# A change to a kernel

A Trainium2 kernel in raw Bass. Each change is traced through the code before it is run; then its result is given, and at the end why.

## The inputs

From the reference program:

~~~python
kernel_name = 'mk_decoder_preln_d1_seqx_r8_6490e1'
~~~

The reference program's inputs, by name, type and shape:

~~~text
x: float32 [16, 128, 256]
ctx_512: float32 [16, 128, 64]
L0_attn_Wr: float32 [256, 256]
L0_attn_br: float32 [256]
L0_attn_Wk: float32 [256, 256]
L0_attn_bk: float32 [256]
L0_attn_Wv: float32 [256, 256]
L0_attn_bv: float32 [256]
L0_attn_Wg: float32 [256, 256]
L0_attn_bg: float32 [256]
L0_attn_Wo: float32 [256, 256]
L0_attn_bo: float32 [256]
L0_attn_ln_g: float32 [256]
L0_attn_ln_b: float32 [256]
L0_attn_maa_k: float32 [256]
L0_attn_maa_v: float32 [256]
L0_attn_maa_r: float32 [256]
L0_attn_maa_g: float32 [256]
L0_attn_time_decay: float32 [32]
L0_attn_time_faaaa: float32 [32]
L0_xattn_Wq: float32 [256, 256]
L0_xattn_Wkv_expand: float32 [512, 64]
L0_xattn_Wout: float32 [256, 256]
L0_ffn_router_w: float32 [8, 256]
L0_ffn_w_gate: float32 [8, 256, 176]
L0_ffn_w_up: float32 [8, 256, 176]
L0_ffn_w_down: float32 [8, 176, 256]
L0_ffn_sw_gate: float32 [256, 704]
L0_ffn_sw_up: float32 [256, 704]
L0_ffn_sw_down: float32 [704, 256]
L0_ffn_shared_gate_w: float32 [256]
~~~

## The kernel

This version passes the check below. Parts that the changes do not touch are left out, as marked.

~~~python
from contextlib import ExitStack
import concourse.bass as bass
from concourse import mybir
F32 = mybir.dt.float32
F32R = mybir.dt.float32r
BF16 = mybir.dt.bfloat16
I32 = mybir.dt.int32
ALU = mybir.AluOpType
ACT = mybir.ActivationFunctionType
AX = mybir.AxisListType.X
P = 128
NEG = -1.0e30
def decoder_layer(nc, x, ctx_in, Wr, br, Wk, bk, Wv, bv, Wg, bg, Wo, bo, ln_g, ln_b,
                  maa_k, maa_v, maa_r, maa_g, time_decay, time_faaaa, Wq, Wkv, Wout,
                  router_w, w_gate, w_up, w_down, sw_gate, sw_up, sw_down, shared_gate_w, out):
    B, T, C = x.shape
    H = time_decay.shape[0]
    N = C // H
    L = ctx_in.shape[2]
    XH = 16
    XD = C // XH
    E, _, I = w_gate.shape
    SI = sw_gate.shape[1]
    KC = C // P
    GB = 4
    NG = B // GB
    GT = GB * T
    HT = GT // 2
    NR = E * I
    NF = NR + SI
    FB = -(-NF // P)
    FP = FB * P
# ... lines 33 to 38 left out
    with es:
# ... lines 40 to 45 left out
        def sem(name):
            return es.enter_context(nc.semaphore(name))
        ident = sb("ident", [P, P], F32)
        identb = sb("identb", [P, P], BF16)
        wA = sb("wA", [P, 4, KC, C], F32)
        wO = sb("wO", [P, KC, C], F32)
        wX = sb("wX", [P, 2, KC, C], F32)
# ... lines 53 to 55 left out
        wGl, rawG = sb_with_view("wGl", "rawG", [P, KC, FP])
        wUl, rawU = sb_with_view("wUl", "rawU", [P, KC, FP])
        wDl, rawD = sb_with_view("wDl", "rawD", [P, FB, C])
        wDh, rawS = sb_with_view("wDh", "rawS", [P, FB, C])
        wRh = sb("wRh", [P, KC, E + 2], F32R)
        wRl = sb("wRl", [P, KC, E + 2], F32R)
        maskS = sb("maskS", [P, P], BF16)
        selc = sb("selc", [P, XH], BF16)
        onesp = sb("onesp", [P, 2, 2 * XD], F32)
        decay = sb("decay", [P, H, P], F32)
        bvB = sb("bvB", [P, C], F32)
        boB = sb("boB", [P, C], F32)
        cols = sb("cols", [P, 9, KC], F32)
        BR, BK, BG, LNG, LNB, MR, MK, MV, MG = range(9)
        mhalf = sb("mhalf", [P, GB], F32)
        rev = sb("rev", [P, E], F32)
        headvar = sb("headvar", [P, KC, H], F32)
        headsel = sb("headsel", [P, KC, P], F32)
        mcol = sb("mcol", [P, 4], F32)
        xcol = sb("xcol", [P, 2], F32)
        xTf, pexB = sb_with_view("xTf", "pexB", [P, 2, KC, GT])
# ... lines 77 to 89 left out
        A = sb("A", [P, 10240], F32)
# ... lines 91 to 96 left out
        VW = 4 * N
        vpad = A[:, 4096:5120].rearrange("p (s n) -> p s n", s=2)
# ... lines 99 to 105 left out
        xvp = A[:, R2 + 2048:R2 + 4096].rearrange("p (b h n) -> p b h n", b=GB, h=XH)
# ... lines 107 to 115 left out
        xT1 = A[:, 1024:2048].rearrange("p (k n) -> p k n", k=KC)
        qT = A[:, 5120:6144].rearrange("p (m t) -> p m t", m=KC)
# ... lines 118 to 123 stand in the diff
            return pex2 if g == 0 and b % 2 else pex
# ... lines 125 to 127 left out
        S = sb("S", [P, 400], F32)
# ... lines 129 to 140 left out
        td = S[:, 320:320 + H]
        tf = S[:, 352:352 + H]
        dist = A[:, R2 + 3656:R2 + 3656 + P]
        v_mean = A[:, R2 + 3784:R2 + 3784 + KC * H].rearrange("p (k h) -> p k h", k=KC)
        v_sum = A[:, R2 + 3848:R2 + 3848 + KC * H].rearrange("p (k h) -> p k h", k=KC)
        b_mean = A[:, R2 + 3912:R2 + 3912 + H]
        cwD = nc.dram_tensor("cw_rows", (NG, E + 1, GT), F32, kind="Internal").ap()
        PSB = es.enter_context(nc.psum_tensor("bank", [P, 8, 512], F32))
        PS = [PSB[:, i, :] for i in range(8)]
        row_in = sem("row_in")
        decay_in = sem("decay_in")
        edge_in = sem("edge_in")
        bias_in = sem("bias_in")
        w_in = [sem(f"w_in{n}") for n in range(9)]
        f_in = sem("f_in")
        ident_made = sem("ident_made")
        consts = sem("consts")
        pads = sem("pads")
        rw_zero = sem("rw_zero")
        w_tp = sem("w_tp")
        w_taken = sem("w_taken")
        v_centred = sem("v_centred")
        router_lo = sem("router_lo")
        head_step = sem("head_step")
        mask_cols = sem("mask_cols")
# ... lines 166 to 175 stand in the diff
        xres_in = sem("xres_in")
# ... lines 177 to 197 left out
        y_part = sem("y_part")
# ... lines 199 to 209 left out
        xvp_zero = sem("xvp_zero")
# ... lines 211 to 251 left out
        out_done = sem("out_done")
# ... lines 253 to 268 stand in the diff
            return n + 1 if n < W_V else n
        wd = w_down.rearrange("e i h -> (e i) h")
        RB = NR // P
        SB = SI // P
        FW = [(wGh, wGl, rawG, 0), (wGh, wGl, rawG, 1), (wUh, wUl, rawU, 0), (wUh, wUl, rawU, 1)]
        FD = [(0, 6), (6, RB), (RB, RB + SB)]
        NFW = len(FW) + len(FD) + 1
        def split_part(n, pool_side):
            if n < 4:
                hi, lo, raw, k = FW[n]
                w = slice(FCUT, NF) if pool_side else slice(0, FCUT)
                return hi[:, k, w], lo[:, k, w], raw[:, k, w]
            if n < 7:
                j0, j1 = FD[n - 4]
                cut = j0 + 2 * (j1 - j0) // 3
                w = slice(cut, j1) if pool_side else slice(j0, cut)
                return wDh[:, w, :], wDl[:, w, :], rawD[:, w, :]
            return wDh[0:64, FB - 1, :], wDl[0:64, FB - 1, :], rawD[0:64, FB - 1, :]
        FCUT = 2 * NF // 3
        def split_hi(n):
            if n < 4:
                hi, lo, raw, k = FW[n]
                return hi[:, k, 0:NF], raw[:, k, 0:NF]
            if n < 7:
                j0, j1 = FD[n - 4]
                return wDh[:, j0:j1, :], rawD[:, j0:j1, :]
            return wDh[0:64, FB - 1, :], rawD[0:64, FB - 1, :]
        F_LANDED = [32, 64, 96, 128, 144, 160, 176, 192]
        def expert_rows(j):
            cuts = sorted({j * P, min((j + 1) * P, NF)} | {n * I for n in range(1, E + 1) if j * P < n * I < (j + 1) * P})
            return [(a - j * P, b - j * P, min(a // I, E)) for a, b in zip(cuts, cuts[1:])]
        def cw_bank(g):
            return 6 if g + 1 < NG else 1
        CW_DMAS = [len(expert_rows(n % FB)) for n in range(FN)]
# ... lines 303 to 305 left out
        POINTS = ["n0", "n1", "n2", "n3", "n4", "n5"] + [f"x{b}{p}" for b in range(GB) for p in "abc"] + ["y0", "r0", "r1"]
        COUNT = dict(n0=1, n1=2, n2=3, n3=2, n4=2, n5=2, y0=1, r0=3, r1=1)
# ... lines 308 to 310 left out
        LAST = dict(COUNT, n2=2, n5=1, r0=5)
        assert sum(COUNT.values()) == sum(LAST.values()) == TICKS
        def ticks_at(g, point):
# ... lines 314 to 323 stand in the diff
            sp.dma_start(td, time_decay.partition_broadcast(P)).then_inc(decay_in, 16)
            for n, v in ((MR, maa_r), (MK, maa_k), (MV, maa_v), (MG, maa_g), (BR, br), (BK, bk), (BG, bg)):
                with nc.allow_non_contiguous_dma(reason="256 values"):
# ... lines 327 to 341 stand in the diff
                for k in range(KC):
                    ks = slice(k * P, (k + 1) * P)
                    sp.dma_start(raw[:, k, 0:NR].rearrange("p (e i) -> p e i", e=E), we[:, ks, :].rearrange("e p i -> p e i")).then_inc(f_in, 16)
                    sp.dma_start(raw[:, k, NR:NF], ws[ks, :]).then_inc(f_in, 16)
            for (j0, j1), src in zip(FD, (wd, wd, sw_down)):
                s0 = (j0 - (RB if j0 >= RB else 0)) * P
                sp.dma_start(rawD[:, j0:j1, :], src[s0:s0 + (j1 - j0) * P, :].rearrange("(j p) c -> p j c", p=P)).then_inc(f_in, 16)
            sp.dma_start(rawD[0:64, FB - 1, :], sw_down[SB * P:SI, :]).then_inc(f_in, 16)
            def ffn_tick(f, n):
                c = f * FN + n
                if n < FN:
                    if c >= CWS:
                        sp.wait_ge(h_scaled, c - CWS + 1)
                    for a, b, e in expert_rows(n % FB):
                        hs = slice((n // FB) * HT, (n // FB + 1) * HT)
                        sp.dma_start(cwb[a:b, c % CWS, :], cwD[f, e, hs].partition_broadcast(b - a)).then_inc(cwb_in[c % CWS], 16)
                for half, when in ((0, FB + 8), (1, TICKS - 1)):
                    if n == when:
                        sp.wait_ge(x3_ready, f * 2 + half + 1)
                        bs = slice(f * GB + 2 * half, f * GB + 2 * half + 2)
                        sp.dma_start(out[bs].rearrange("b t c -> t b c"), res[:, f % 2, 2 * half:2 * half + 2, :]).then_inc(out_done, 16)
            def point(g, name):
                if g:
                    for n in ticks_at(g, name):
                        ffn_tick(g - 1, n)
# ... lines 367 to 391 left out
        def _(pool):
            done = [0]
            def made(ins):
                done[0] += 1
                ins.then_inc(consts, 1)
                pool.wait_ge(consts, done[0])
            made(pool.memset(ident[:], 0.0))
            made(pool.affine_select(out=ident[:], in_=ident[:], compare_op=ALU.not_equal, fill=1.0, base=0,
                                    pattern=[[-1, P]], channel_multiplier=1))
            pool.sem_inc(ident_made, 1)
            pool.iota(dist, pattern=[[1, P]], base=-1, channel_multiplier=-1,
                      allow_small_or_imprecise_dtypes=True).then_inc(dist_made, 1)
            pool.wait_ge(dist_made, 1)
            pool.tensor_scalar(dist, dist, 0.0, None, ALU.max).then_inc(dist_made, 1)
            made(pool.memset(mhalf[:], -0.5))
            made(pool.memset(headvar[:], 1.0 / N))
# ... lines 408 to 414 stand in the diff
                pool.tensor_scalar(ve[:, i, :], mv[:, i, :, 1], LN_EPS, None, ALU.add).then_inc(ln_var[s], 1)
# ... lines 416 to 418 left out
            def zero_edge(g):
                if g:
# ... lines 421 to 431 stand in the diff
                    pool.wait_ge(r_ready, g * 2 + m + 1)
                if u == 0:
                    pool.wait_ge(mask_cols, 1)
                    if g:
                        pool.wait_ge(xn_turned[2], g * 4)
                if u >= 2:
# ... lines 438 to 474 stand in the diff
                    pool.wait_ge(h_hi, c + 1)
                    pool.tensor_tensor(hT[:, c % 2, 1, :], hb[:, c % 2, :], hT[:, c % 2, 0, :].bitcast(F32),
                                       ALU.subtract).then_inc(h_lo, 1)
                if n < FN:
                    c = f * FN + n
# ... lines 480 to 504 stand in the diff
                point(g, "n3")
                point(g, "n4")
                point(g, "n5")
                for b in range(GB):
# ... lines 509 to 512 left out
                    for i in range(4):
                        pool.wait_ge(p_exp, g * 16 + 4 * b + i + 1)
                        e3 = weights_of(g, b)[:, i, :].rearrange("p (h t) -> p h t", h=4)
                        pool.affine_select(out=e3, in_=e3, compare_op=ALU.is_ge, fill=0.0, base=0,
                                           pattern=[[0, 4], [1, T]], channel_multiplier=-1).then_inc(p_ready, 1)
# ... lines 518 to 526 left out
                if g + 1 < NG:
                    receptance(g + 1, 0)
                    receptance(g + 1, 1)
            for n in range(TICKS):
                ffn_tick(NG - 1, n)
# ... lines 532 to 539 stand in the diff
                act.wait_ge(w_tp, n + 1)
                act.activation(dst, PS[W_BANK[n]][:, :].rearrange("p (i o) -> p i o", i=KC), ACT.Copy).then_inc(w_taken, 1)
            take_weight(0, wA[:, 0])
            take_weight(1, wA[:, 1])
            take_weight(3, wA[:, 3])
            def mixed_input(g):
                act.wait_ge(xn_turned[0], g * 4 + 4)
                act.wait_ge(edge_zero, g + 1)
                act.activation(xnT[:, 0, :, 1:T + 1], PS[2][:, :].rearrange("p (b t) -> p b t", b=GB), ACT.Copy).then_inc(xnT_act, 1)
            def take_rk(g):
# ... lines 550 to 554 left out
                for m in range(2):
                    act.wait_ge(proj_done, g * 8 + 2 + m + 1)
                    act.activation(kT[:, m, :], PS[3 + m][:, :], ACT.Identity, bias=cols[:, BK, m:m + 1]).then_inc(k_ready, 1)
            def take_g(g):
                for m in range(2):
                    act.wait_ge(proj_done, g * 8 + 6 + m + 1)
                    act.activation(gact[:, m, :], PS[4 if m == 0 else 2][:, :], ACT.Silu, bias=cols[:, BG, m:m + 1]).then_inc(g_ready, 1)
            def pad_v(g, u):
                half, b = u // 4, u % 4
# ... lines 564 to 570 stand in the diff
                               vt[:, b, half * P:(half + 1) * P].rearrange("p (h n) -> p h n", n=N), ACT.Copy).then_inc(vpad_ready, 1)
            def take_y(g, e):
                act.wait_ge(y_part, g * 8 + 2 * (e + 1))
                if e:
                    act.wait_ge(var_done, g * 4 + e)
                act.activation(y_part_of(e), PS[4][:, 0:QT], ACT.Copy).then_inc(y_copied, 1)
                act.activation(y_sq, PS[4][:, 0:QT], ACT.Square).then_inc(y_squared, 1)
            def ffn_tick(f, n):
                if 1 <= n <= FN:
# ... lines 580 to 583 left out
                    act.activation(hT[:, c % 2, 0, :], hb[:, c % 2, :], ACT.Copy).then_inc(h_hi, 1)
                if n < FN:
                    c = f * FN + n
                    act.wait_ge(gu_ready, c + 1)
# ... lines 588 to 618 stand in the diff
                for e in range(3):
# ... lines 620 to 625 stand in the diff
                point(g, "n0")
                act.wait_ge(kp_ready, g * 4 + 4)
                if g == 0:
                    act.wait_ge(mask_cols, 2)
                for m in range(2):
                    for w in range(2):
                        act.activation(kbd[:, m, w, :].rearrange("p (q e t) -> p e q t", q=2, e=2),
                                       PSB[:, 1:3, m * HT:(m + 1) * HT].rearrange("p e (q t) -> p e q t", q=2), ACT.Copy,
                                       scale=xcol[:, w:w + 1]).then_inc(kbd_ready, 1)
# ... lines 635 to 683 left out
                if g + 1 < NG:
                    take_g(g + 1)
                act.wait_ge(cw_turned, g + 1)
                act.activation(cwT, PS[cw_bank(g)][0:E + 1, :], ACT.Copy).then_inc(cwT_ready, 1)
# ... lines 688 to 690 left out
        def _(pe):
# ... lines 692 to 697 stand in the diff
                        last = nc.tensor.transpose(bank[:, o * P:(o + 1) * P], kv_raw[:, o].rearrange("p d l -> p (d l)"), ident[:])
                elif n == W_RT:
                    for k in range(KC):
                        last = nc.tensor.transpose(bank[:, k * (E + 2):(k + 1) * (E + 2)], rw_raw[:, k * P:(k + 1) * P],
                                                   ident[0:E + 2, 0:E + 2])
                else:
# ... lines 704 to 710 stand in the diff
                    pe.wait_ge(xn_ready[s], g * 4 + b + 1)
# ... lines 712 to 717 stand in the diff
                    n = 2 * i + m
                    bank = PS[RING[n % 3]]
                    if n == 0 and g:
                        pe.wait_ge(yT_ready, g * 4)
                    elif n == 3 or n == 4:
                        pe.wait_ge(r_ready, g * 2 + n - 2)
                    elif n == 5 or n == 6:
# ... lines 725 to 755 left out
            def down(f, n):
# ... lines 757 to 761 left out
                for b in range(2):
# ... lines 763 to 766 left out
                    last = mm(o, lo[:, t], wDh[:, j, :], start=False, stop=j == FB - 1, skip_group_check=True)
# ... lines 768 to 773 left out
            def point(g, name):
                if g:
# ... lines 776 to 794 stand in the diff
                    if u == 0:
                        if g == 0:
                            pe.wait_ge(w_taken, taken_by_act(8))
# ... lines 798 to 850 left out
                for m in range(2):
                    for e in range(2):
                        rows = slice(L * e, L * e + L)
                        mm(PS[1 + e][:, m * HT:(m + 1) * HT], wK[rows, m * P:(m + 1) * P], cT[rows, :], start=m == 0, stop=True,
                           skip_group_check=True).then_inc(kp_ready, 1)
                for q in range(2):
                    for e in range(2):
                        rows = slice(L * e, L * e + L)
                        last = mm(PS[3 if e == 0 else 0][:, q * C:(q + 1) * C], cT[rows, q * T:(q + 1) * T], wK[rows, C:2 * C],
                                  start=q == 0, stop=True, skip_group_check=True)
# ... lines 861 to 866 stand in the diff
                for m in range(2):
                    for b in range(GB):
                        rows = slice(32 * b, 32 * b + 32)
                        last = mm(PS[b][:, m * P:(m + 1) * P], headsel[rows, m, :], gn_y[rows, :], start=True, stop=True,
# ... lines 871 to 876 stand in the diff
                            if q == 0:
                                pe.wait_ge(*ready[k])
                            for b in range(2):
                                t = slice((2 * q + b) * T, (2 * q + b + 1) * T)
                                last = mm(PS[banks[q]][:, b * C:(b + 1) * C], src[:, k, t], w[:, k, :], start=k == 0 and b == 0,
# ... lines 882 to 887 stand in the diff
                point(g, "n5")
                pe.wait_ge(xT1_act, g + 1)
                pe.wait_ge(xT1_dve, g + 1)
                for m in range(2):
                    if m == 1:
                        pe.wait_ge(x1_ready, g * 2 + 1)
                    for k in range(KC):
                        last = mm(PS[3 + m][:, :], wX[:, 0, k, m * P:(m + 1) * P], xT1[:, k, :], start=k == 0, stop=k == 1)
# ... lines 896 to 935 left out
                def attend(b):
                    pe.wait_ge(p_ready, g * 16 + 4 * b + 4)
                    if b and g:
                        pe.wait_ge(yT_ready, g * 4 + b)
                    for m in range(2):
                        for s in range(2):
                            for w in range(2):
                                for i in range(4):
                                    v = xvp[:, b, 8 * m + 2 * i + w, :] if s == 0 else onesp[:, w, :]
                                    a = (2 * s + m) * T
                                    last = mm(PS[attend_bank(g, b)][32 * i:32 * i + 32, a:a + T], v, weights_of(g, b)[:, i, (2 * m + w) * T:(2 * m + w + 1) * T],
                                              start=w == 0, stop=w == 1, skip_group_check=True)
                    last.then_inc(o_part, 1)
                if g == 0:
                    query_scores(0)
                    query_scores(1)
                    for b in (0, 2):
                        turn_maxima(b)
                        key_scores(b)
# ... lines 955 to 964 stand in the diff
                        query_scores(b)
# ... lines 966 to 970 left out
                        attend(b)
# ... lines 972 to 1007 left out
        def _(dve):
# ... lines 1009 to 1011 left out
            def layer_stats(s, g, src):
                i = 0 if s == 0 else 1
                for b in range(GB):
                    nc.vector.bn_stats(st[:, i, b, :], src[:, b, :]).then_inc(ln_stats[s], 1)
# ... lines 1016 to 1018 left out
            def layer_apply(s, g, src, dst):
                i = 0 if s == 0 else 1
                dve.wait_ge(ln_rstd[s], g + 1)
# ... lines 1022 to 1035 stand in the diff
                dve.wait_ge(edge_zero, g + 1)
                nc.vector.tensor_copy(xnT[:, 1, :, 1:T + 1], PS[3][:, :].rearrange("p (b t) -> p b t", b=GB)).then_inc(xnT_dve, 1)
                dve.wait_ge(xnT_act, g + 1)
                tt(XX[:, 0], xnT[:, 0, :, 0:T], xnT[:, 0, :, 1:T + 1], ALU.subtract).then_inc(xx_ready, 1)
                dve.wait_ge(xnT_dve, g + 1)
                tt(XX[:, 1], xnT[:, 1, :, 0:T], xnT[:, 1, :, 1:T + 1], ALU.subtract).then_inc(xx_ready, 1)
            def mixed_input(g, c):
                i, k = c // 2, c % 2
                if c < 2:
                    dve.wait_ge(xx_ready, g * 2 + c + 1)
                if c >= 4:
                    dve.wait_ge(proj_done, g * 8 + 2 * (i - 2) + 2)
                stt(xm[:, c % 4, :].rearrange("p (b t) -> p b t", b=GB), XX[:, k], cols[:, MR + i, k:k + 1],
                    xnT[:, k, :, 1:T + 1], ALU.mult, ALU.add).then_inc(xm_ready, 1)
            def take_v(g):
                for q in range(2):
                    dve.wait_ge(proj_done, g * 8 + 4 + q + 1)
# ... lines 1053 to 1102 stand in the diff
            def ffn_tick(f, n):
                if n - 3 in (FB - 1, FN - 1):
                    half = (n - 3) // FB
                    dve.wait_ge(down_done, f * FN + (half + 1) * FB)
                    r = res[:, f % 2, 2 * half:2 * half + 2, :]
                    tt(r, pair(PS[7]), r, ALU.add).then_inc(x3_ready, 1)
                if n < FN:
                    c = f * FN + n
                    dve.wait_ge(silu_done, c + 1)
                    tt(hb[:, c % 2, :], hb[:, c % 2, :], PS[5 + c % 2][:, HT:GT], ALU.mult).then_inc(gu_used, 1)
            def point(g, name):
# ... lines 1114 to 1130 stand in the diff
                    if u >= 2 and i == 0:
                        dve.wait_ge(y_part, g * 8 + u - 1)
                    tt(att[:, (u % 2) * 4 + i, :].rearrange("p (j t) -> p j t", j=4),
                       PS[SCORE_BANKS[(4 * u + i) % 7]][:, :].rearrange("p (j t) -> p j t", j=4),
                       decay[:, first:first + 4, :], ALU.mult).then_inc(pt_ready, 1)
# ... lines 1136 to 1143 stand in the diff
                        dve.wait_ge(s_ready, g * 32 + 32)
                        ins = ts(gn_var, PS[4][:, 2 * P:3 * P], GN_EPS, None, ALU.add)
                    else:
                        dve.wait_ge(gn_step, g * GN_STEPS + n)
                        n -= 1
                        if n == 0:
                            ins = tt(gn_var, PS[4][:, 3 * P:4 * P], gn_var, ALU.add)
# ... lines 1151 to 1208 left out
                def attended(b):
                    dve.wait_ge(o_part, g * 4 + b + 1)
                    if b:
                        dve.wait_ge(yT_ready, g * 4 + b)
                    nc.vector.reciprocal(rec, PS[attend_bank(g, b)][:, 2 * P:4 * P]).then_inc(rec_ready, 1)
                    dve.wait_ge(rec_ready, g * 4 + b + 1)
                    tt(yT[:, :, b * T:(b + 1) * T], PS[attend_bank(g, b)][:, 0:2 * P].rearrange("p (m t) -> p m t", m=KC),
                       rec.rearrange("p (m t) -> p m t", m=KC), ALU.mult).then_inc(yT_ready, 1)
                if g == 0:
                    maxima(0)
                    maxima(1)
                    dve.wait_ge(x_in, 16 * (g + 2))
# ... lines 1221 to 1233 stand in the diff
                    for b in range(GB):
# ... lines 1235 to 1320 left out
~~~

## The check

Each version is built for the chip and then run in the instruction-level simulator with its race detector on. The run must end, and the outputs must be finite and agree with the reference within bounds. A version can fail by a data race, a semaphore race, a deadlock, NaN or inf, wrong values, a read of memory that it has not written, or a refusal by the build. The simulator fills memory that was never written with NaN and refuses most reads of bytes that still belong to an earlier tile. The race detector takes semaphore waits and drains, with what follows from them, as order. Queue order serves between TensorE's matmuls and transposes, except in the row-tile case below; on another engine it does not order a compute instruction's write after an earlier compute instruction's read, whatever the distance. It also counts as data races, when nothing orders them, two engines on one PSUM bank and 32-partition quadrant, reads included; two matmuls from different row tiles of one tiling mode into one bank and quadrant; and two Pool instructions in which different Q7 cores both read or both write the same 16 partitions, the cores being counted from each operand's start partition. A wait on an engine's compute instruction covers its earlier compute instructions. Most reads of SBUF or PSUM bytes last written under another tensor's name are refused, padding included.

## Change 1, to the kernel above

~~~diff
--- before.py
+++ after.py
@@ -118,6 +118,7 @@
         pex = A[:, 0:2048].rearrange("p (i n) -> p i n", i=4)
         yT = gact
         pex2 = pexB[:].rearrange("p z k n -> p (z k) n")
+        bonus = pexB[:].rearrange("p z k n -> p (z k n)").rearrange("p (h t) -> p h t", h=H // 2)
         def score_base(g, b):
             return 4 * (b % 2) if g == 0 else 0
         def weights_of(g, b):
@@ -166,10 +167,11 @@
         dist_made = sem("dist_made")
         td_exp = sem("td_exp")
         td_neg = sem("td_neg")
-        decay_arg = sem("decay_arg")
         decay_exp = sem("decay_exp")
         decay_cut = sem("decay_cut")
-        decay_ready = sem("decay_ready")
+        decay_low = sem("decay_low")
+        decay_high = sem("decay_high")
+        bonus_made = sem("bonus_made")
         f_hi = sem("f_hi")
         f_lo = [sem("f_lo_dve"), sem("f_lo_pool")]
         x_in = sem("x_in")
@@ -253,16 +255,17 @@
         R_EXP = 14
         R_STEPS = 20
         GN_STEPS = 13
-        CONSTS = 2 + 1 + 3 + 1 + 3 * GB + 2 + 2 + E + 9 + 3
+        HEADVAR_MADE = 2 + 1 + 3
+        CONSTS = HEADVAR_MADE + 1 + 3 * GB + 2 + 2 + E + 9 + 3
         block = es.enter_context(nc.Block())
-        sq = [Wr, Wk, Wv, Wg, None, Wo, Wq, Wout, None]
-        W_V, W_KV, W_RT = 2, 4, 8
+        sq = [Wr, Wk, Wv, Wg, Wo, Wq, Wout]
+        W_V, W_O, W_Q, W_OUT, W_KV, W_RT = 2, 4, 5, 6, 7, 8
         sq_raw = [rawS[:].rearrange("p j c -> p (j c)")[:, n * 512:(n + 1) * 512].rearrange("p (o i) -> p o i", o=KC) for n in range(7)]
-        raw_of = {0: 0, 1: 1, 2: 2, 3: 3, 5: 4, 6: 5, 7: 6}
         flatS = rawS[:].rearrange("p j c -> p (j c)")
         kv_raw = flatS[:, 3584:4096].rearrange("p (o d l) -> p o d l", o=4, d=2)
         rw_raw = flatS[0:E + 2, 4096:4096 + C]
-        W_BANK = [0, 1, 5, 6, 7, 0, 1, 5, 6]
+        W_BANK = [0, 1, 5, 6, 7, 0, 1, 6, 7]
+        W_SINCE = {W_Q: 0, W_OUT: 1, W_KV: 3, W_RT: W_O}
         W_EARLY = 4
         SCORE_BANKS = [0, 1, 2, 3, 5, 6, 7]
         def taken_by_act(n):
@@ -314,10 +317,9 @@
             count = LAST if g == NG - 1 else COUNT
             first = sum(count[p] for p in POINTS[:POINTS.index(point)])
             return range(first, first + count[point])
-        PIECES = ["n0", "n2", "n3", "n5", "x0a", "x0b", "x2a", "x2b"]
-        assert len(PIECES) == NFW
-        def piece_at(point):
-            return PIECES.index(point) if point in PIECES else None
+        HIGH_AT = dict(n1=(3, 4), n2=(5, 6, 7))
+        LOW_AT = dict(n2=(0,), n3=(1,), n5=(2, 3), x0a=(4, 5), x2a=(6, 7))
+        LOW_POOL_AT = dict(n5=(3,), x1c=(4,), x3c=(5, 6))
         @block.sync
         def _(sp):
             sp.dma_start(tokx, x[0:GB].rearrange("b t c -> t b c")).then_inc(x_in, 16)
@@ -327,15 +329,15 @@
                     sp.dma_start(cols[:, n, :], v.rearrange("(k p) -> p k", p=P)).then_inc(row_in, 16)
             sp.dma_start(tf, time_faaaa.partition_broadcast(P)).then_inc(row_in, 16)
             sp.dma_start(bvB[:], bv.partition_broadcast(P)).then_inc(bias_in, 16)
-            for n, v in ((LNG, ln_g), (LNB, ln_b)):
-                with nc.allow_non_contiguous_dma(reason="256 values"):
-                    sp.dma_start(cols[:, n, :], v.rearrange("(k p) -> p k", p=P)).then_inc(edge_in, 16)
-            sp.dma_start(boB[:], bo.partition_broadcast(P)).then_inc(edge_in, 16)
             for d in range(2):
                 sp.dma_start(kv_raw[:, :, d, :], Wkv.rearrange("(o p) l -> p o l", p=P)).then_inc(w_in[W_KV], 16)
             sp.wait_ge(rw_zero, 1)
             sp.dma_start(rw_raw[0:E, :], router_w).then_inc(w_in[W_RT], 16)
             sp.dma_start(rw_raw[E:E + 1, :], shared_gate_w.unsqueeze(0)).then_inc(w_in[W_RT], 16)
+            for n, v in ((LNG, ln_g), (LNB, ln_b)):
+                with nc.allow_non_contiguous_dma(reason="256 values"):
+                    sp.dma_start(cols[:, n, :], v.rearrange("(k p) -> p k", p=P)).then_inc(edge_in, 16)
+            sp.dma_start(boB[:], bo.partition_broadcast(P)).then_inc(edge_in, 16)
             for n in range(W_EARLY):
                 sp.wait_ge(w_in[n], 16)
             for raw, we, ws in ((rawG, w_gate, sw_gate), (rawU, w_up, sw_up)):
@@ -408,7 +410,20 @@
             for base, sign in ((0, 1), (N - 1, -1)):
                 made(pool.affine_select(out=headvar[:], in_=headvar[:], compare_op=ALU.is_ge, fill=0.0, base=base,
                                         pattern=[[sign * P, KC], [-sign * N, H]], channel_multiplier=sign))
-            headvar_made = done[0]
+            assert done[0] == HEADVAR_MADE, done[0]
+            made(pool.memset(vpad, 0.0))
+            VPAD_MADE = done[0]
+            made(pool.memset(identb[:], 0.0))
+            made(pool.affine_select(out=identb[:], in_=identb[:], compare_op=ALU.not_equal, fill=1.0, base=0,
+                                    pattern=[[-1, P]], channel_multiplier=1))
+            made(pool.memset(maskS[:], 0.0))
+            made(pool.affine_select(out=maskS[:], in_=maskS[:], compare_op=ALU.is_ge, fill=NEG, base=0,
+                                    pattern=[[-1, P]], channel_multiplier=1))
+            made(pool.memset(onesp[:], 0.0))
+            for w in range(2):
+                made(pool.memset(onesp[:, w, XD * w:XD * w + XD], 1.0))
+            for n in range(E):
+                made(pool.memset(rev[:, n:n + 1], float(E - n)))
             def layer_rstd(s, g):
                 i = 0 if s == 0 else 1
                 pool.wait_ge(ln_mean[s], g * 4 + 4)
@@ -421,11 +436,6 @@
                     pool.wait_ge(o_part, g * 4)
                 pool.memset(xnT[:, :, :, 0:1], 0.0).then_inc(edge_zero, 1)
             zero_edge(0)
-            made(pool.memset(vpad, 0.0))
-            for hs in (slice(0, H // 2), slice(H // 2, H)):
-                pool.wait_ge(decay_exp, 1 + hs.start // (H // 2))
-                pool.affine_select(out=decay[:, hs, :], in_=decay[:, hs, :], compare_op=ALU.is_gt, fill=0.0, base=0,
-                                   pattern=[[0, H // 2], [1, P]], channel_multiplier=-1).then_inc(decay_cut, 1)
             def receptance(g, u):
                 m, b = u // 4, u % 4
                 if b == 0:
@@ -438,37 +448,33 @@
                     pool.wait_ge(s_ready, g * 32 + 4 * (u - 1))
                 pool.tensor_tensor(rbd[:, u % 2, :, :], rT[:, m, b * T:(b + 1) * T].unsqueeze(1).to_broadcast([P, 4, T]),
                                    mcol[:].unsqueeze(2).to_broadcast([P, 4, T]), ALU.mult).then_inc(rbd_ready, 1)
-            receptance(0, 0)
-            receptance(0, 1)
             for b in range(GB):
                 rows = headsel[32 * b:32 * b + 32]
                 made(pool.memset(rows, 1.0))
                 for base, sign in ((0, 1), (N - 1, -1)):
                     made(pool.affine_select(out=rows, in_=rows, compare_op=ALU.is_ge, fill=0.0, base=base,
                                             pattern=[[sign * P, KC], [sign, P]], channel_multiplier=-sign * N))
-            made(pool.memset(identb[:], 0.0))
-            made(pool.affine_select(out=identb[:], in_=identb[:], compare_op=ALU.not_equal, fill=1.0, base=0,
-                                    pattern=[[-1, P]], channel_multiplier=1))
-            made(pool.memset(maskS[:], 0.0))
-            made(pool.affine_select(out=maskS[:], in_=maskS[:], compare_op=ALU.is_ge, fill=NEG, base=0,
-                                    pattern=[[-1, P]], channel_multiplier=1))
-            for n in range(E):
-                made(pool.memset(rev[:, n:n + 1], float(E - n)))
             made(pool.memset(selc[:], 0.0))
             for base in range(0, -P, -XH):
                 made(pool.affine_select(out=selc[:], in_=selc[:], compare_op=ALU.not_equal, fill=1.0, base=base,
                                         pattern=[[-1, XH]], channel_multiplier=1))
-            made(pool.memset(onesp[:], 0.0))
-            for w in range(2):
-                made(pool.memset(onesp[:, w, XD * w:XD * w + XD], 1.0))
             assert done[0] == CONSTS, done[0]
+            def decay_cut_half(n):
+                hs = slice(n * H // 2, (n + 1) * H // 2)
+                pool.wait_ge(decay_exp, n + 1)
+                pool.affine_select(out=decay[:, hs, :], in_=decay[:, hs, :], compare_op=ALU.is_gt, fill=0.0, base=0,
+                                   pattern=[[0, H // 2], [1, P]], channel_multiplier=-1).then_inc(decay_cut, 1)
+            def diagonal(n):
+                hs = slice(H // 2 + n * H // 4, H // 2 + (n + 1) * H // 4)
+                pool.tensor_tensor(decay[:, hs, :], decay[:, hs, :], bonus[:, n * H // 4:(n + 1) * H // 4, :], ALU.add).then_inc(decay_high, 1)
+            decay_cut_half(0)
+            receptance(0, 0)
+            receptance(0, 1)
+            decay_cut_half(1)
+            pool.wait_ge(decay_cut, 2)
+            pool.wait_ge(bonus_made, 2)
             for t in (wGh, wGl, wUh, wUl):
                 pool.memset(t[:, :, NF:FP].bitcast(F32), 0.0).then_inc(pads, 1)
-            pool.wait_ge(pads, 4)
-            pool.wait_ge(w_tp, 9)
-            for t in (wDh, wDl):
-                pool.memset(t[64:P, FB - 1, :].bitcast(F32), 0.0).then_inc(pads, 1)
-            pool.wait_ge(pads, 6)
             def ffn_tick(f, n):
                 if 1 <= n <= FN:
                     c = f * FN + n - 1
@@ -480,25 +486,38 @@
                     pool.wait_ge(gu_used, c + 1)
                     pool.wait_ge(cwb_in[c % CWS], cwb_landed(f, n))
                     pool.tensor_tensor(hb[:, c % 2, :], hb[:, c % 2, :], cwb[:, c % CWS, :], ALU.mult).then_inc(h_scaled, 1)
+            def split_low(n):
+                pool.wait_ge(f_hi, n + 1)
+                hi, lo, raw = split_part(n, True)
+                pool.tensor_tensor(lo, raw, hi.bitcast(F32), ALU.subtract).then_inc(f_lo[1], 1)
             def point(g, name):
                 if g:
                     for n in ticks_at(g, name):
                         ffn_tick(g - 1, n)
-                elif piece_at(name) is not None and piece_at(name) < NFW - 1:
-                    n = piece_at(name)
-                    pool.wait_ge(f_hi, n + 1)
-                    hi, lo, raw = split_part(n, True)
-                    pool.tensor_tensor(lo, raw, hi.bitcast(F32), ALU.subtract).then_inc(f_lo[1], 1)
+                else:
+                    for n in LOW_POOL_AT.get(name, ()):
+                        split_low(n)
             for g in range(NG):
                 for u in range(2, 8):
                     receptance(g, u)
-                pool.wait_ge(y_part, g * 8 + 8)
-                pool.memset(xvp, 0.0).then_inc(xvp_zero, 1)
-                point(g, "n0")
+                    if g == 0 and u == 2:
+                        diagonal(0)
+                    elif g == 0 and u == 3:
+                        diagonal(1)
+                    elif g == 0 and u >= 5:
+                        split_low(u - 5)
                 if g == 0:
                     pool.wait_ge(edge_in, 48)
                 pool.wait_ge(xres_in, g * 16 + 16)
                 pool.tensor_tensor(res[:, g % 2], res[:, g % 2], boB[:].unsqueeze(1).to_broadcast([P, GB, C]), ALU.add).then_inc(xbo_ready, 1)
+                pool.wait_ge(y_part, g * 8 + 8)
+                pool.memset(xvp, 0.0).then_inc(xvp_zero, 1)
+                if g == 0:
+                    pool.wait_ge(w_tp, 9)
+                    for t in (wDh, wDl):
+                        pool.memset(t[64:P, FB - 1, :].bitcast(F32), 0.0).then_inc(pads, 1)
+                    pool.wait_ge(pads, 6)
+                point(g, "n0")
                 point(g, "n1")
                 point(g, "n2")
                 layer_rstd(1, g)
@@ -532,8 +551,7 @@
         @block.scalar
         def _(act):
             for n, src in enumerate(sq):
-                if src is not None:
-                    act.dma_start(sq_raw[raw_of[n]], src.rearrange("(o p) i -> p o i", p=P)).then_inc(w_in[n], 16)
+                act.dma_start(sq_raw[n], src.rearrange("(o p) i -> p o i", p=P)).then_inc(w_in[n], 16)
             act.wait_ge(decay_in, 16)
             act.activation(td, td, ACT.Exp).then_inc(td_exp, 1)
             def take_weight(n, dst):
@@ -564,7 +582,7 @@
                 if u == 0:
                     act.wait_ge(v_ready, g * 2 + 2)
                     if g == 0:
-                        act.wait_ge(consts, 2 + 4 + 1)
+                        act.wait_ge(consts, HEADVAR_MADE + 1)
                 if u >= 2:
                     act.wait_ge(y_part, g * 8 + u - 1)
                 act.activation(vpad[:, u % 2, :].rearrange("p (h n) -> p h n", n=VW)[:, :, 0:N],
@@ -588,31 +606,46 @@
                     if c >= 2:
                         act.wait_ge(h_lo, c - 1)
                     act.activation(hb[:, c % 2, :], PS[5 + c % 2][:, 0:HT], ACT.Silu).then_inc(silu_done, 1)
+            def split_high(n):
+                act.wait_ge(f_in, F_LANDED[n])
+                if n == 4:
+                    act.wait_ge(w_tp, 9)
+                hi, raw = split_hi(n)
+                act.activation(hi, raw, ACT.Copy).then_inc(f_hi, 1)
             def point(g, name):
                 if g:
                     for n in ticks_at(g, name):
                         ffn_tick(g - 1, n)
-                elif piece_at(name) is not None:
-                    n = piece_at(name)
-                    act.wait_ge(f_in, F_LANDED[n])
-                    if n == 4:
-                        act.wait_ge(w_tp, 9)
-                    hi, raw = split_hi(n)
-                    act.activation(hi, raw, ACT.Copy).then_inc(f_hi, 1)
+                else:
+                    for n in HIGH_AT.get(name, ()):
+                        split_high(n)
+            def decay_powers(n):
+                if n == 0:
+                    act.wait_ge(td_neg, 1)
+                    act.wait_ge(dist_made, 2)
+                for h in range(n * H // 2, (n + 1) * H // 2):
+                    last = act.activation(decay[:, h, :], dist, ACT.Exp, scale=td[:, h:h + 1])
+                last.then_inc(decay_exp, 1)
+            def bonus_half(n):
+                if n == 0:
+                    act.wait_ge(row_in, 16 * 8)
+                for h in range(n * H // 4, (n + 1) * H // 4):
+                    last = act.activation(bonus[:, h, :], ident[:], ACT.Copy, scale=tf[:, H // 2 + h:H // 2 + h + 1])
+                last.then_inc(bonus_made, 1)
+            bonus_half(0)
             mixed_input(0)
-            for n in range(2):
-                act.wait_ge(decay_arg, n + 1)
-                hs = slice(n * H // 2, (n + 1) * H // 2)
-                act.activation(decay[:, hs, :], decay[:, hs, :], ACT.Exp).then_inc(decay_exp, 1)
+            take_weight(W_O, wO[:])
+            take_weight(W_Q, wX[:, 0])
+            take_weight(W_OUT, wX[:, 1])
+            decay_powers(0)
             take_rk(0)
-            take_g(0)
+            decay_powers(1)
+            bonus_half(1)
             act.wait_ge(w_tp, W_KV + 1)
             act.activation(wK[:], PS[W_BANK[W_KV]][:, :], ACT.Copy).then_inc(w_taken, 1)
-            take_weight(5, wO[:])
-            take_weight(6, wX[:, 0])
-            take_weight(7, wX[:, 1])
             act.wait_ge(w_tp, W_RT + 1)
             act.activation(wRh[:], PS[W_BANK[W_RT]][:, 0:KC * (E + 2)].rearrange("p (k e) -> p k e", k=KC), ACT.Copy).then_inc(w_taken, 1)
+            take_g(0)
             for g in range(NG):
                 pad_v(g, 0)
                 pad_v(g, 1)
@@ -620,6 +653,8 @@
                     pad_v(g, 2 * e + 2)
                     pad_v(g, 2 * e + 3)
                     take_y(g, e)
+                    if g == 0:
+                        split_high(e)
                 take_y(g, 3)
                 act.wait_ge(ctx_turned, g + 1)
                 act.activation(cT, PS[0][:, 0:HT], ACT.Copy).then_inc(cT_ready, 1)
@@ -692,6 +727,8 @@
             mm = nc.tensor.matmul
             def turn_weight(n):
                 pe.wait_ge(w_in[n], 32 if n in (W_KV, W_RT) else 16)
+                if n in W_SINCE:
+                    pe.wait_ge(w_taken, taken_by_act(W_SINCE[n]))
                 bank = PS[W_BANK[n]]
                 if n == W_KV:
                     for o in range(4):
@@ -704,7 +741,7 @@
                     for i in range(KC):
                         for o in range(KC):
                             last = nc.tensor.transpose(bank[:, i * C + o * P:i * C + (o + 1) * P],
-                                                       sq_raw[raw_of[n]][:, o, i * P:(i + 1) * P], ident[:])
+                                                       sq_raw[n][:, o, i * P:(i + 1) * P], ident[:])
                 last.then_inc(w_tp, 1)
             def turn_norm(s, g, src, bank):
                 for b in range(GB):
@@ -712,6 +749,12 @@
                     for k in range(KC):
                         last = nc.tensor.transpose(PS[bank + k][:, b * T:(b + 1) * T], src[:, b, k * P:(k + 1) * P], ident[:])
                     last.then_inc(xn_turned[s], 1)
+            def idle_product(n, bank, early=False):
+                for _ in range(n):
+                    if early:
+                        mm(PS[bank][:, 0:P], ident[:], ident[:], start=True, stop=True)
+                    else:
+                        mm(PS[bank][:, :], identb[:], identb[:].unsqueeze(1).to_broadcast([P, 4, P]), start=True, stop=True)
             RING = [4, 2, 3]
             def project(g, i):
                 for m in range(2):
@@ -776,19 +819,21 @@
                     for n in ticks_at(g, name):
                         ffn_tick(g - 1, n)
             pe.wait_ge(ident_made, 1)
+            idle_product(8, 7, True)
             for n in range(W_EARLY):
                 turn_weight(n)
+            idle_product(5, 7, True)
             turn_norm(0, 0, tokx, 2)
-            pe.wait_ge(w_taken, taken_by_act(W_EARLY - 1))
+            for n in range(W_EARLY, W_KV):
+                turn_weight(n)
+            idle_product(5, 4, True)
             project(0, 0)
             project(0, 1)
+            turn_weight(W_KV)
+            turn_weight(W_RT)
             pe.wait_ge(v_centred, 1)
             project(0, 2)
             project(0, 3)
-            for n in range(W_EARLY, 9):
-                if n == 8:
-                    pe.wait_ge(w_taken, 3)
-                turn_weight(n)
             for g in range(NG):
                 def scores(u):
                     m, t = u // 4, slice((u % 4) * T, (u % 4 + 1) * T)
@@ -861,6 +906,9 @@
                         if q == 1:
                             last.then_inc(vp_ready, 1)
                 point(g, "n1")
+                if g == 0:
+                    pe.wait_ge(consts, CONSTS)
+                    idle_product(10, 7)
                 pe.wait_ge(kbd_ready, g * 4 + 4)
                 pe.wait_ge(xvp_ready, g * 4 + 4)
                 pe.wait_ge(gn_step, g * GN_STEPS + GN_STEPS)
@@ -871,6 +919,8 @@
                                   skip_group_check=True)
                     last.then_inc(rstd_spread, 1)
                 point(g, "n2")
+                if g == 0:
+                    idle_product(6, 7)
                 def out_projection(src, ready, w, banks, done):
                     for q in range(2):
                         for k in range(KC):
@@ -882,6 +932,8 @@
                                           stop=k == 1, skip_group_check=True)
                         last.then_inc(done, 1)
                 out_projection(gact, [(y_gated, g * 2 + 1), (y_gated, g * 2 + 2)], wO, (4, 0), wo_ready)
+                if g == 0:
+                    idle_product(22, 7)
                 point(g, "n3")
                 point(g, "n4")
                 turn_norm(1, g, tok1, 1)
@@ -955,10 +1007,9 @@
                         turn_maxima(b + 1)
                         key_scores(b + 1)
                         attend(b)
+                        attend(b + 1)
                         if b == 0:
                             query_scores(2)
-                        attend(b + 1)
-                        if b == 0:
                             query_scores(3)
                 else:
                     for b in range(GB):
@@ -1022,14 +1073,16 @@
                 for b in range(GB):
                     ts(dst[:, b, :], src[:, b, :], mv[:, i, b, 0:1], rstd[:, i, b:b + 1], ALU.subtract, ALU.mult).then_inc(xn_ready[s], 1)
             nc.vector.memset(rw_raw, 0.0).then_inc(rw_zero, 1)
+            dve.wait_ge(consts, HEADVAR_MADE)
+            nc.vector.tensor_reduce(mcol[:], headvar[:, 0, 0:P // N].rearrange("p (q j) -> p j q", j=4), AX, ALU.add).then_inc(head_step, 1)
+            dve.wait_ge(head_step, 1)
+            ts(mcol[:], mcol[:], float(N), None, ALU.mult).then_inc(mask_cols, 1)
+            dve.wait_ge(mask_cols, 1)
+            nc.vector.tensor_reduce(xcol[:], mcol[:].rearrange("p (w j) -> p w j", w=2), AX, ALU.add).then_inc(mask_cols, 1)
             dve.wait_ge(td_exp, 1)
             ts(td, td, 1.0e30, -1.0, ALU.min, ALU.mult).then_inc(td_neg, 1)
             dve.wait_ge(x_in, 16)
             layer_stats(0, 0, tokx)
-            def decay_args(n):
-                hs = slice(n * H // 2, (n + 1) * H // 2)
-                tt(decay[:, hs, :], dist.unsqueeze(1).to_broadcast([P, H // 2, P]), td[:, hs].unsqueeze(2).to_broadcast([P, H // 2, P]),
-                   ALU.mult).then_inc(decay_arg, 1)
             layer_apply(0, 0, tokx, tokx)
             def input_differences(g):
                 dve.wait_ge(xn_turned[0], g * 4 + 4)
@@ -1053,50 +1106,38 @@
                     if q == 0:
                         dve.wait_ge(xm_ready, g * 8 + 8)
                         if g == 0:
-                            dve.wait_ge(head_step, 5)
+                            dve.wait_ge(head_step, 6)
                     tt(vt[:, 2 * q:2 * q + 2, :], pair(PS[2 if q == 0 else 3]), bvB[:].unsqueeze(1).to_broadcast([P, 2, C]),
                        ALU.add).then_inc(v_ready, 1)
-            def decay_diagonal(n):
-                dve.wait_ge(decay_cut, n + 1)
-                for h in range(n * H // 2, (n + 1) * H // 2):
-                    stt(decay[:, h, :], ident[:], tf[:, h:h + 1], decay[:, h, :], ALU.mult, ALU.add).then_inc(decay_ready, 1)
             input_differences(0)
             dve.wait_ge(row_in, 16 * 8)
             for c in range(4):
                 mixed_input(0, c)
-            dve.wait_ge(td_neg, 1)
-            dve.wait_ge(dist_made, 2)
-            decay_args(0)
             dve.wait_ge(w_tp, W_V + 1)
             by_head = PS[W_BANK[W_V]][:, :].rearrange("p (k h n) -> p k h n", k=KC, n=N)
             nc.vector.tensor_reduce(v_sum, by_head, AX, ALU.add).then_inc(head_step, 1)
-            dve.wait_ge(head_step, 1)
+            dve.wait_ge(head_step, 2)
             ts(v_mean, v_sum, 1.0 / N, None, ALU.mult).then_inc(head_step, 1)
-            dve.wait_ge(head_step, 2)
+            dve.wait_ge(head_step, 3)
             for k in range(KC):
                 ins = tt(wA[:, 2, k, :].rearrange("p (h n) -> p h n", n=N), by_head[:, k],
                          v_mean[:, k, :].unsqueeze(2).to_broadcast([P, H, N]), ALU.subtract)
             ins.then_inc(v_centred, 1)
+            mixed_input(0, 4)
+            mixed_input(0, 5)
             dve.wait_ge(bias_in, 16)
             bv_head = bvB[:].rearrange("p (h n) -> p h n", n=N)
             nc.vector.tensor_reduce(b_mean, bv_head, AX, ALU.add).then_inc(head_step, 1)
-            dve.wait_ge(head_step, 3)
+            dve.wait_ge(head_step, 4)
             ts(b_mean, b_mean, 1.0 / N, None, ALU.mult).then_inc(head_step, 1)
-            dve.wait_ge(head_step, 4)
+            dve.wait_ge(head_step, 5)
             tt(bv_head, bv_head, b_mean.unsqueeze(2).to_broadcast([P, H, N]), ALU.subtract).then_inc(head_step, 1)
-            mixed_input(0, 4)
-            mixed_input(0, 5)
-            decay_args(1)
             mixed_input(0, 6)
             mixed_input(0, 7)
-            decay_diagonal(0)
+            dve.wait_ge(decay_cut, 1)
+            for h in range(H // 2):
+                stt(decay[:, h, :], ident[:], tf[:, h:h + 1], decay[:, h, :], ALU.mult, ALU.add).then_inc(decay_low, 1)
             take_v(0)
-            dve.wait_ge(consts, 2 + 1 + 3)
-            nc.vector.tensor_reduce(mcol[:], headvar[:, 0, 0:P // N].rearrange("p (q j) -> p j q", j=4), AX, ALU.add).then_inc(head_step, 1)
-            dve.wait_ge(head_step, 6)
-            ts(mcol[:], mcol[:], float(N), None, ALU.mult).then_inc(mask_cols, 1)
-            dve.wait_ge(mask_cols, 1)
-            nc.vector.tensor_reduce(xcol[:], mcol[:].rearrange("p (w j) -> p w j", w=2), AX, ALU.add).then_inc(mask_cols, 1)
             dve.wait_ge(w_taken, taken_by_act(W_RT))
             tt(wRl[:], PS[W_BANK[W_RT]][:, 0:KC * (E + 2)].rearrange("p (k e) -> p k e", k=KC), wRh[:].bitcast(F32),
                ALU.subtract).then_inc(router_lo, 1)
@@ -1114,17 +1155,17 @@
                 if g:
                     for n in ticks_at(g, name):
                         ffn_tick(g - 1, n)
-                elif piece_at(name) is not None:
-                    n = piece_at(name)
-                    dve.wait_ge(f_hi, n + 1)
-                    hi, lo, raw = split_part(n, False)
-                    tt(lo, raw, hi.bitcast(F32), ALU.subtract).then_inc(f_lo[0], 1)
+                else:
+                    for n in LOW_AT.get(name, ()):
+                        dve.wait_ge(f_hi, n + 1)
+                        hi, lo, raw = split_part(n, False)
+                        tt(lo, raw, hi.bitcast(F32), ALU.subtract).then_inc(f_lo[0], 1)
             for g in range(NG):
                 X = res[:, g % 2]
                 def weigh(u, i):
                     first = 16 * (u // 4) + 4 * i
                     if g == 0 and i == 0 and u % 4 == 0:
-                        dve.wait_ge(decay_ready, (u // 4 + 1) * H // 2)
+                        dve.wait_ge(*((decay_low, H // 2) if u == 0 else (decay_high, 2)))
                     if u == 1 and i == 2 and g:
                         dve.wait_ge(cw_out, 16 * g)
                     dve.wait_ge(s_ready, g * 32 + 4 * u + i + 1)
@@ -1136,8 +1177,6 @@
                 for u in range(8):
                     for i in range(4):
                         weigh(u, i)
-                    if g == 0 and u == 1:
-                        decay_diagonal(1)
                 def norm_step(n):
                     if n == 0:
                         dve.wait_ge(var_done, g * 4 + 4)
@@ -1221,13 +1260,11 @@
                     layer_stats(0, g + 1, tokx)
                     point(g, "x0a")
                     attended(0)
+                    attended(1)
                     maxima(2)
-                    attended(1)
                     maxima(3)
                     layer_apply(0, g + 1, tokx, tokx)
-                    point(g, "x0b")
                     point(g, "x2a")
-                    point(g, "x2b")
                     attended(2)
                     attended(3)
                 else:
~~~

### Trace

**Step 1. Hunks in order.**
- `bonus`: a view of pexB, 16 heads × 128 when H = 32.
- Semaphores: `decay_arg` and `decay_ready` go; `decay_low`, `decay_high`, `bonus_made` come.
- HEADVAR_MADE = 6; CONSTS is regrouped. `sq` is packed to seven entries; W_O..W_RT become 4..8; W_BANK ends 6, 7; W_SINCE is new.
- PIECES becomes HIGH_AT, LOW_AT and LOW_POOL_AT.
- SP: the three `edge_in` DMAs move after the Wkv and router DMAs.
- Pool: constants move ahead of the first norm; the decay cuts are split around `receptance`; `diagonal` is new; the pads for wDh/wDl, `xbo_ready` and `split_low` move.
- ACT: dense weight copies, `decay_powers`, `bonus_half`, `split_high`, and a later `take_g`.
- PE: weight order, waits, `idle_product`, and the order of attends and query scores.
- DVE: mask columns first, `head_step` renumbered, low diagonal only, attended order.

**Step 2. Constants.** Is the count still right? ident 2, mhalf 1, headvar 1+2 give 6, which meets `assert done[0] == HEADVAR_MADE`. Then vpad 1 (the 7th), identb 2, maskS 2, onesp 3, rev E, headsel 4·3 = 12, selc 1+8 = 9. The total is 35+E, and CONSTS = 6+1+12+2+2+E+9+3 = 35+E. `act.wait_ge(consts, HEADVAR_MADE + 1)` is exactly the vpad memset. `made` waits after each instruction, so every count is one instruction.

**Step 3. Head steps.** The mcol reduction makes 1, v_sum 2, v_mean 3, b_mean 4, its scaling 5, bvB 6. The waits read 1, 2, 3, 4, 5, and `take_v` waits 6. mcol reads headvar behind consts 6. mask_cols 1 is the scaled mcol and 2 is xcol. The same-engine reads after writes all have waits; the Trainium skill's VectorE page says that the DRAIN does not make such a read safe.

**Step 4. Weight banks.** Turns run 0,1,2,3 into banks 0,1,5,6; then 4,5,6 into 7,0,1; then KV into 6 and RT into 7. `taken_by_act` gives 0→1, 1→2, 3→3, 4→4, up to 8→8. ACT takes 0,1,3,4,5,6,KV,RT, which is those counts in order. W_Q (bank 0) waits 1, W_OUT (bank 1) waits 2, KV (bank 6) waits 3, RT (bank 7) waits 4. Every overwritten bank has been drained.

**Step 5. Removed PE wait.** `pe.wait_ge(w_taken, taken_by_act(W_EARLY - 1))` guarded the weight reads of `project`. Can project(0,0) and (0,1) read wA too early? W_OUT's wait for 2 covers wA[0] and wA[1]. wA[3] for project(0,3) is covered by KV's wait for 3. wA[2] is covered by v_centred, which also means DVE is done with bank 5. All reads remain ordered.

**Step 6. Router bank.** wRl reads bank 7 on DVE behind w_taken 8, so ACT's read of it is over. Scores reach bank 7 at flat index 6 (u=1, i=2), where the old bank 6 was index 5 (u=1, i=1). The PE wait on router_lo, if it stands in `scores`, is left out. Nothing printed shows it depending on the bank number, so this stays a residual risk.

**Step 7. Decay.** dist_made 2 and td_neg 1 precede the Exp with `scale=td[:, h:h + 1]`, a legal pointer scale. n=0 covers heads 0..15 and n=1 heads 16..31; the last Exp of each increments decay_exp, and a wait on it covers the earlier ones. Pool cuts half n behind n+1. DVE adds heads 0..15 behind decay_cut 1 and makes decay_low 16 = H//2. Pool adds 16..23 and 24..31 behind decay_cut 2 and bonus_made 2, making decay_high 2. `weigh` uses heads 0..15 for u<4 and waits decay_high at u=4. The value is the same sum: exp(dist·td), cut, plus ident·tf.

**Step 8. bonus.** Is ident ready for ACT? bonus_half(0) follows take_weight(0), whose w_tp came after PE's ident_made. tf is covered by row_in 128, which is eight DMAs. h = 0..7 and 8..15 use tf 16..31. Both the write and the read go through pexB, so no foreign name is read. Pool's reads end before its receptance(0,4), and the later users of these bytes (pex2, xTf) come after the y_part chain that needs decay_high.

**Step 9. dist lifetime.** dist is now read by ACT until decay_powers(1), while Pool may already write rbd 0 and 1 and DVE may run take_v. xvp covers dist, but its memset is after decay_exp 2 in Pool's waits. The layouts of rbd, vt and att are left out. That is an open risk, with no printed overlap.

**Step 10. Start-up cycle.** Pool blocks on decay_exp 1. ACT reaches it after xn_turned 4, edge_zero 1 and w_tp 7. PE reaches w_tp 7 with w_taken 1 and 2 and xn_ready, and edge_zero is earlier in Pool. take_rk needs projections 0 and 1, which need DVE's mixed inputs and r_ready only. DVE's decay_cut 1 precedes take_v and needs only decay_powers(0). decay_powers(1) and bonus_half(1) follow take_rk, and take_g follows wRh, whose w_tp 9 comes before project(0,2). No cycle appears.

**Step 11. FFN splits.** ACT high parts: 0,1,2 in the y loop, 3,4 at n1, 5,6,7 at n2, ascending, so f_hi n+1 is exact. DVE low: 0,1,2,3,4,5,6,7. Pool low: 0,1,2,3,4,5,6; part 7 has no Pool share, as before. Pool's split_low(0) after receptance 5 needs f_hi 1, which follows take_y(0,0) and y_part 2. split_low(1) before receptance 7 needs y_part 4. split_low(2) needs y_part 6, and receptance 7 is already issued by then. None of these needs a later receptance. Pads: four early, two behind w_tp 9, and the wait for 6 is met. Rows 64..127 are disjoint from the split of rows 0..63, and the memset of wDh over rawS stays behind w_tp 9.

**Step 12. res and boB.** edge_in 48 is three DMAs, still complete. The add now precedes xvp's memset and point n0. In g=1 it waits xres_in 32; the SP line that issues that DMA is left out, so a cycle cannot be excluded there, though none is visible.

**Step 13. Idle products.** The early ones write bank 7 before W_O's transposes and bank 4 before project's first `start`; both are TensorE queue order. At n1 the last score in bank 7 is index 27 (u=6, i=3), and DVE's read of it precedes the later y_part. FFN's use of PS[7] is only for g≥1. identb sits behind `pe.wait_ge(consts, CONSTS)`. 512 fp32 columns are one bank, and the moving operand is 4×128 = 512. Whether the builder minds 3-D against 2-D is not printed.

**Step 14. Attention order.** PE issues attend 0, attend 1, query 2, query 3. DVE takes attended 0, 1, then maxima 2, 3. attend(1) needs p_ready 8, fed by key_scores(1), which is already issued. A query that waits on yT_ready finds it produced before DVE blocks on maxima. The two orders match.

**Step 15. Forecast.** No fault is shown. The riskiest new access is Pool's read of `bonus` with its in-place add to decay, closed by `pool.wait_ge(bonus_made, 2)` and `pool.wait_ge(decay_cut, 2)`. A race over dist or bank 7 ranks next, then a cycle over xres_in. The version is expected to pass.

Verdict before the run: it passes the check (chance of passing: 75 in 100).

### Result

The version failed with a semaphore race.

~~~text
SemaphoreRace: Activation (I-1670) waits for semaphore $113 f_in >= 32, which can be met by SP (I-80) (incremented it to 16), SP (I-81) (incremented it to 32) and also by SP (I-90) (incremented it to 176), SP (I-91) (incremented it to 192): on hardware the wait may pass after either.
~~~

## Trying a fix

Activation's wait for `f_in >= 32` is `split_high(0)`. Twelve SP DMAs increment `f_in`: I-80 and I-81 bring rawG's first half, I-90 and I-91 the two last `sw_down` pieces. SP waits for nothing between them, so the last two are ordered neither after this wait nor after the counted two. The change moved the wait from n0, behind `ctx_turned`, into the y loop; likely a later DMA's completion had ordered it before. Each piece needs its own counter, waited for in full; a wait for 192 would delay the early split. Another moved line has a fault: the pads on `t[64:P, FB - 1, :]` follow xvp's memset with no Pool wait that covers it, and different Q7 cores write partitions 64 to 127. `xvp_zero` must be waited for first.

~~~diff
--- before.py
+++ after.py
@@ -154,5 +154,5 @@
         bias_in = sem("bias_in")
         w_in = [sem(f"w_in{n}") for n in range(9)]
-        f_in = sem("f_in")
+        f_in = [sem(f"f_in{n}") for n in range(8)]
         ident_made = sem("ident_made")
         consts = sem("consts")
@@ -297,5 +297,5 @@
                 return wDh[:, j0:j1, :], rawD[:, j0:j1, :]
             return wDh[0:64, FB - 1, :], rawD[0:64, FB - 1, :]
-        F_LANDED = [32, 64, 96, 128, 144, 160, 176, 192]
+        F_LANDED = [32, 32, 32, 32, 16, 16, 16, 16]
         def expert_rows(j):
             cuts = sorted({j * P, min((j + 1) * P, NF)} | {n * I for n in range(1, E + 1) if j * P < n * I < (j + 1) * P})
@@ -341,13 +341,13 @@
             for n in range(W_EARLY):
                 sp.wait_ge(w_in[n], 16)
-            for raw, we, ws in ((rawG, w_gate, sw_gate), (rawU, w_up, sw_up)):
+            for piece, raw, we, ws in ((0, rawG, w_gate, sw_gate), (2, rawU, w_up, sw_up)):
                 for k in range(KC):
                     ks = slice(k * P, (k + 1) * P)
-                    sp.dma_start(raw[:, k, 0:NR].rearrange("p (e i) -> p e i", e=E), we[:, ks, :].rearrange("e p i -> p e i")).then_inc(f_in, 16)
-                    sp.dma_start(raw[:, k, NR:NF], ws[ks, :]).then_inc(f_in, 16)
-            for (j0, j1), src in zip(FD, (wd, wd, sw_down)):
+                    sp.dma_start(raw[:, k, 0:NR].rearrange("p (e i) -> p e i", e=E), we[:, ks, :].rearrange("e p i -> p e i")).then_inc(f_in[piece + k], 16)
+                    sp.dma_start(raw[:, k, NR:NF], ws[ks, :]).then_inc(f_in[piece + k], 16)
+            for n, ((j0, j1), src) in enumerate(zip(FD, (wd, wd, sw_down))):
                 s0 = (j0 - (RB if j0 >= RB else 0)) * P
-                sp.dma_start(rawD[:, j0:j1, :], src[s0:s0 + (j1 - j0) * P, :].rearrange("(j p) c -> p j c", p=P)).then_inc(f_in, 16)
-            sp.dma_start(rawD[0:64, FB - 1, :], sw_down[SB * P:SI, :]).then_inc(f_in, 16)
+                sp.dma_start(rawD[:, j0:j1, :], src[s0:s0 + (j1 - j0) * P, :].rearrange("(j p) c -> p j c", p=P)).then_inc(f_in[4 + n], 16)
+            sp.dma_start(rawD[0:64, FB - 1, :], sw_down[SB * P:SI, :]).then_inc(f_in[7], 16)
             def ffn_tick(f, n):
                 c = f * FN + n
@@ -515,4 +515,5 @@
                 if g == 0:
                     pool.wait_ge(w_tp, 9)
+                    pool.wait_ge(xvp_zero, 1)
                     for t in (wDh, wDl):
                         pool.memset(t[64:P, FB - 1, :].bitcast(F32), 0.0).then_inc(pads, 1)
@@ -608,5 +609,5 @@
                     act.activation(hb[:, c % 2, :], PS[5 + c % 2][:, 0:HT], ACT.Silu).then_inc(silu_done, 1)
             def split_high(n):
-                act.wait_ge(f_in, F_LANDED[n])
+                act.wait_ge(f_in[n], F_LANDED[n])
                 if n == 4:
                     act.wait_ge(w_tp, 9)
~~~

Pieces 0 to 3 count two DMAs to 32 and pieces 4 to 7 one DMA to 16, so no uncounted increment is left on any of the eight semaphores. The `xvp_zero` wait covers all earlier Pool instructions and stands after the memset that raises it, so it cannot deadlock. Seven more semaphores should fit. What remains is a hidden fault on left-out lines, such as the life of `dist` or the router bank. Chance of passing: 66 in 100.

The patched version passed the check.

The run confirms that the version with both edits passes the check; it was not run on a chip. Eight semaphores, each awaited at its full total, cure the `f_in` fault and keep the early split. No run tested the `xvp_zero` wait alone, so the need for it is not proven; it gives up only an overlap of Pool's memsets. That a later DMA's completion had ordered the old wait is a guess at left-out lines.

## Why change 1 failed

A wait for a count is safe from an uncounted DMA increment that can be in flight then only when that increment is ordered after the wait or after the increments counted. The Trainium skill's DMA page gives the ground: the SDMA engines finish independently, so two DMAs in flight on one semaphore can fill each other's count, and a total of 32 does not say whose bytes landed. On a chip ACT could therefore read rows of `rawG` not yet landed.

Before the change no printed wait on `f_in` gave more protection: DMAs and thresholds were the same. The first wait only stood later, at point `n0`; what ordered it there is likely in left-out lines.

The moved pads fall under a second rule, that two Pool instructions whose different Q7 cores write the same partitions need a wait that covers the first, or an explicit drain, between them. No message reported it.

The trace in hindsight. Step 11 went wrong. It checked that `f_hi` n+1 is exact and never opened the wait in front of it, `act.wait_ge(f_in, F_LANDED[n])`. `F_LANDED = [32, 64, 96, 128, 144, 160, 176, 192]` beside the `.then_inc(f_in, 16)` of twelve DMAs shows running totals over DMAs in flight, and the new `split_high(e)` in the y loop shows the wait moving earlier.

Step 11 also passed over the order of the moved pads against xvp's memset. `pool.memset(xvp, 0.0)` starts at partition 0, and `pool.memset(t[64:P, FB - 1, :].bitcast(F32), 0.0)` starts at 64. Counted from each start, core 4 and core 0 both write partitions 64 to 79. Between them stood only `pool.wait_ge(w_tp, 9)`, which orders neither against the other. By the stated check that is likely a data race, and the hazard is real on trn2; the failing run did not report it, and the patched version adds the wait.

Step 15 falls with step 11: its "No fault is shown" is false, and its list of risks names neither `f_in` nor the pads.

The counts in steps 2, 3 and 4 hold on recount.

To carry over. When a change moves a wait on a DMA semaphore earlier, list every DMA that increments it and can be in flight then; a threshold below their full total is safe only if each increment it leaves out is ordered after the wait or after the increments it counts.
